# A change to a kernel

A Trainium2 kernel in raw Bass for eight cores. Each change is traced through the code before it is run; then its result is given, and at the end why.

## The inputs

From the reference program:

~~~python
kernel_name = 'mk_seq_preln_d1_jaxref_r4_9e2440'
~~~

The reference program's inputs, by name, type and shape, before any split over the cores:

~~~text
L0_attn_x: float32 [2, 1024, 512]
L0_attn_wq: float32 [512, 512]
L0_attn_wk: float32 [512, 128]
L0_attn_wv: float32 [512, 128]
L0_attn_wo: float32 [512, 512]
L0_ffn_gate_W_packed: int32 [4096, 256]
L0_ffn_gate_scales: float32 [4096, 16]
L0_ffn_up_W_packed: int32 [4096, 256]
L0_ffn_up_scales: float32 [4096, 16]
L0_ffn_down_W_packed: int32 [512, 2048]
L0_ffn_down_scales: float32 [512, 128]
~~~

## The kernel

This version passes the check below. Parts that the changes do not touch are left out, as marked.

~~~python
from contextlib import ExitStack
import concourse.bass as bass
import numpy as np
from concourse import mybir
F32 = mybir.dt.float32
F32R = mybir.dt.float32r
BF16 = mybir.dt.bfloat16
FP8 = mybir.dt.float8e5
I32 = mybir.dt.int32
U32 = mybir.dt.uint32
U8 = mybir.dt.uint8
ALU = mybir.AluOpType
ACT = mybir.ActivationFunctionType
AX_X = mybir.AxisListType.X
P = 128
CORES = 8
B, T, D = 2, 1024, 512
HEADS, KV_HEADS, HD = 16, 4, 32
REP = HEADS // KV_HEADS
KV = KV_HEADS * HD
MLP, QBLOCK = 4096, 32
DC = D // P
BANK = 512
EPS = 1e-5
MASKED = -1e30
GELU_C, GELU_A = 0.7978845608028654, 0.044715
SHARE = CORES // B
OWN = T // SHARE
OWN_TILES = OWN // P
# ... lines 30 to 44 stand in the diff
        def sem(name):
            return ctx.enter_context(nc.semaphore(name))
        def sems(prefix, names):
            return (sem(prefix + n) for n in names.split())
        def in_scope(scope):
            return lambda name, cols, dt=F32: scope.enter_context(nc.sbuf_tensor(name, [P, cols], dt))
        sb = in_scope(ctx)
        x_own = sb("x_own", OWN_TILES * D)
# ... lines 53 to 59 stand in the diff
        neg_mean = sb("neg_mean", TILES)
        var_eps = sb("var_eps", TILES)
        rstd = sb("rstd", TILES)
        minus_half = sb("minus_half", 1)
        neg_part = [sb(f"neg_part{r}", REP * OWN_TILES) for r in range(4)]
        neg_max = [sb(f"neg_max{r}", REP) for r in range(4)]
        max_parts = [sb(f"max_parts{r}", REP * 2, F32R) for r in range(4)]
        xn = [sb(f"xn{r}", D) for r in range(2)]
        lhs_hi = [sb(f"lhs_hi{r}", D, F32R) for r in range(2)]
        lhs_lo = [sb(f"lhs_lo{r}", D, F32R) for r in range(2)]
        attn = [sb(f"attn{r}", D) for r in range(OWN_TILES)]
# ... lines 71 to 73 left out
        signs = sb("signs", 3 * PADDED, U32)
        high_bits = sb("high_bits", 3 * PADDED, U32)
        values = [sb(f"values{r}", 2 * WORDS // 4, U32) for r in range(VALUES)]
        gu_s = [sb(f"gu_s{r}", D) for r in range(2)]
        dn_s = sb("dn_s", D)
        w32 = [sb(f"w32_{r}", 2 * D) for r in range(W_RING)]
# ... lines 80 to 86 stand in the diff
            q_stack = [q_stacks[u // 2][:, u % 2 * REP * P:(u % 2 + 1) * REP * P]
                       for u in range(OWN_TILES * KV_HEADS)]
            with ExitStack() as scope_a:
                sb = in_scope(scope_a)
                x_keys = sb("x_keys", KEY_TILES * D)
# ... lines 92 to 94 left out
                rope = sb("rope", TILES * ROPE_W)
# ... lines 96 to 99 left out
            with ExitStack() as scope_b:
                sb = in_scope(scope_b)
                wo_hi, wo_lo = sb("wo_hi", DC * D, F32R), sb("wo_lo", DC * D, F32R)
                with ExitStack() as scope_wo:
                    wo_raw = in_scope(scope_wo)("wo_raw", DC * D)
# ... lines 105 to 113 stand in the diff
        dn_hi = [sb(f"dn_hi{r}", 2 * D, F32R) for r in range(2)]
        dn_lo = [sb(f"dn_lo{r}", 2 * D, F32R) for r in range(2)]
        y_buf = [sb(f"y_buf{r}", 2 * OWN) for r in range(2)]
        act_hi = [sb(f"act_hi{r}", 2 * OWN, F32R) for r in range(2)]
        act_lo = [sb(f"act_lo{r}", 2 * OWN, F32R) for r in range(2)]
        psum = ctx.enter_context(nc.psum_tensor("psum", [P, 8 * BANK], F32))
        def bank(n, cols=BANK, at=0):
            return psum[:, n * BANK + at:n * BANK + at + cols]
        own_dma, rope_dma, mask_dma, wo_dma = sems("", "own_dma rope_dma mask_dma wo_dma")
        w_dma = [sem("w_kv_dma"), sem("w_q_dma")]
        keys_dma = [sem(f"keys_dma{n}") for n in range(KEY_TILES)]
        codes_dma = [sem(f"codes_dma{r}") for r in range(2)]
        gu_s_dma = [sem(f"gu_s_dma{r}") for r in range(2)]
# ... lines 127 to 143 stand in the diff
        d_gate, d_up, d_square, d_inner, d_tanh, d_gelu, d_y, d_y_hi, d_y_lo, d_down, d_sum, d_out = sems(
            "d_", "gate up square inner tanh gelu y y_hi y_lo down sum out")
        def wait(eng, semaphore, value):
            if value > 0:
                eng.wait_ge(semaphore, value)
        def f32(ap):
            return ap.bitcast(F32)
        def heads_of(ap, n):
            return ap.rearrange("p (h d) -> p h d", h=n)
# ... lines 153 to 155 left out
        tiles = [(False, n) for n in range(BEFORE_OWN)] + [(True, n) for n in range(OWN_TILES)] + [
            (False, n) for n in range(BEFORE_OWN, KEY_TILES)]
        def tile_at(i):
            return tiles[i] if 0 <= i < TILES else (None, None)
        def rows_of(own, n):
            return (x_own if own else x_keys)[:, n * D:(n + 1) * D]
        def rope_of(own, n):
            return (n if own else OWN_TILES + n) * ROPE_W
        def w_piece(buf, own):
            return buf[:, 0:DC * D] if own else buf[:, DC * D:DC * (D + 2 * KV)]
        def w_chunk(buf, own, c):
# ... lines 167 to 173 stand in the diff
        UNITS = OWN_TILES * KV_HEADS
        A_XN, A_XT, A_HI, A_LO, A_PROJ, A_ROPE, A_ROT, A_V = 0, 1, 1, 1, 2, 3, 3, 3
# ... lines 176 to 186 left out
        for u in range(UNITS):
            qt = unit(u)[0]
            parts, used = [], 0
            for kb in range(KEY_TILES // OWN_TILES * (qt + 1)):
                skip = max(0, STEP * (kb - KEY_TILES // OWN_TILES * qt))
                cols = REP * (P - skip)
                if used + cols > BANK:
                    chunks.append((u, tuple(parts)))
                    parts, used = [], 0
                parts.append((kb, skip, used))
                used += cols
            chunks.append((u, tuple(parts)))
        CHUNKS = len(chunks)
        FIRST = [min(j for j, (v, _) in enumerate(chunks) if v == u) for u in range(UNITS)]
        LAST = [max(j for j, (v, _) in enumerate(chunks) if v == u) for u in range(UNITS)]
        def chunk_cols(j):
# ... lines 203 to 209 stand in the diff
            piece_slot.insert(0, int(np.floor(at)))
            at -= 1 / RATES[unit(u)[0]]
        LEAD_B = -piece_slot[0]
        maxima_at = {FIRST[u] - LEAD_MAXIMA: u for u in range(UNITS)}
        C_AT, C_PROJ, C_X, C_XN, C_XT, C_LAST = 1, 3, 4, 5, 6, 7
        c_base = [LAST[(t + 1) * KV_HEADS - 1] + LAG_SCALED for t in range(OWN_TILES)]
        C_PARTS = [(0, 0, KV_HEADS, c_base[0]), (1, 0, 2, FIRST[UNITS - 1] - 1), (1, 2, 3, LAST[UNITS - 2] + LAG_SCALED),
                   (1, 3, 4, c_base[1])]
        def c_parts(j, lag):
            return [n for n, (_, _, _, at) in enumerate(C_PARTS) if at + lag == j]
# ... lines 220 to 234 left out
        items = []
        for j in SLOTS_B:
            items += [(j, "piece", n, (b_part_max, n + 1)) for n in pieces_at(j)]
            if j in maxima_at:
                items.append((j, "maxima", maxima_at[j], (b_mt_sb, maxima_at[j] + 1)))
            if j - LAG_OUT_PS in LAST:
# ... lines 241 to 247 stand in the diff
        free_banks = [(0, (a_xt_lo, TILES)), (1, (a_xt_lo, TILES)), (2, (a_rope, TILES - 1))]
        place_of, joined = {}, False
        for j, kind, n, free in items:
            if not joined and j + START_B >= SLOTS_A.stop:
                free_banks.insert(0, (7, (a_kt_sb, KEY_TILES)))
                joined = True
            place_of[kind, n] = free_banks.pop(0)
            if (kind, n) != ("c_proj", OWN_TILES - 1):
                free_banks.append((place_of[kind, n][0], free))
        def item_bank(kind, n):
# ... lines 258 to 271 stand in the diff
        def value_columns(q, m):
            return values[q % VALUES][:, m * 2 * P:(m + 1) * 2 * P].bitcast(FP8)
        def scale_columns(src, m):
            return src[:, m * 2 * P:(m + 1) * 2 * P].unsqueeze(1).broadcast_to([P, 4, 2 * P])
# ... lines 276 to 279 left out
        def weight_slot(q, m):
            return w32[weight_order(q, m) % W_RING]
# ... lines 282 to 287 left out
        GATE, UP, UNPACKED, GU_SCALES, DN_SCALES = (0, 1), 2, 3, 4, 5
        block = ctx.enter_context(nc.Block())
        @block.sync
        def _(sp):
# ... lines 292 to 301 left out
            sp.dma_start(mask_q[:], mask_q_in.bitcast(BF16)).then_inc(mask_dma, 16)
            sp.dma_start(mask_k[:], mask_k_in.bitcast(BF16)).then_inc(mask_dma, 16)
            for n in range(BEFORE_OWN, KEY_TILES):
                load_keys(n)
            sp.dma_start(dn_s[:], dn_scales_in).then_inc(dn_s_dma, 16)
# ... lines 307 to 316 stand in the diff
                    sp.wait_ge(a_k_parts, KEY_TILES)
                    sp.wait_ge(a_rope, TILES)
                    sp.dma_start(wo_raw[:].rearrange("p (c n) -> p c n", c=DC),
                                 wo_in.rearrange("(c p) n -> p c n", p=P)).then_inc(wo_dma, 16)
            for t in range(OWN_TILES):
                sp.wait_ge(d_out, t + 1)
                sp.dma_start(out[t * P:(t + 1) * P, :], rows_of(True, t)).then_inc(out_dma, 16)
            sp.wait_ge(out_dma, 16 * OWN_TILES)
        @block.gpsimd
        def _(pool):
            pool.memset(minus_half[:], -0.5).then_inc(pool_consts, 1)
            pool.memset(ident[:], 0.0).then_inc(pool_consts, 1)
            pool.memset(ident_bf[:], 0.0).then_inc(pool_consts, 1)
            for r in range(2):
                pool.memset(f32(k_parts[r][:].rearrange("p (g c) -> p g c", g=KV_HEADS)[:, :, 0:HD]), 0.0
# ... lines 332 to 340 stand in the diff
                            ).then_inc(pool_consts, 1)
            for m in (ident[:], ident_bf[:]):
                pool.affine_select(out=m, in_=m, compare_op=ALU.not_equal, fill=1.0, base=0,
# ... lines 344 to 351 stand in the diff
                                   ALU.add).then_inc(veps_sem, 1)
                pool.wait_ge(veps_sem, n + 1)
                pool.tensor_tensor(rstd[:, n:n + 1], var_eps[:, n:n + 1], minus_half[:],
                                   ALU.pow).then_inc(rstd_sem, 1)
            def phase_a(j):
                if j < TILES:
                    pool.wait_ge(a_mean, j + 1)
                    pool.tensor_scalar(neg_mean[:, j:j + 1], mean_var[:, 2 * j:2 * j + 1], -1.0, None,
                                       ALU.mult).then_inc(a_neg_mean, 1)
# ... lines 361 to 369 left out
                if own is not None:
                    r, heads = i % 2, HEADS if own else KV_HEADS
                    dst = q_nat[n] if own else k_nat[n % 2]
# ... lines 373 to 390 left out
            def maximum_parts(n):
                u, _, c = pieces[n]
                maximum = maxima_of(u)[:, :, 0]
                if c > 0:
                    maximum = neg_max[u % 4][:]
                    pool.wait_ge(b_max, u - KV_HEADS + 1)
                else:
                    pool.wait_ge(b_part_max, n + 1)
                wait(pool, b_mt_ps, u - 3)
# ... lines 400 to 402 left out
                pool.tensor_tensor(both[:, :, 1], maximum, f32(both[:, :, 0]), ALU.subtract).then_inc(b_max_parts, 1)
            def phase_b(j):
                if 0 <= (c := j - WO_AT - 1) < DC:
# ... lines 406 to 416 stand in the diff
                if (t := c_tile(j, C_X)) is not None:
                    inverse_deviation(t, c_mean, c_veps, c_rstd)
# ... lines 419 to 425 left out
            pool.wait_ge(c_xt_lo, OWN_TILES)
            for i in range(GROUPS):
# ... lines 428 to 434 left out
                pool.tensor_tensor(act_lo[i % 2][:], y_buf[i % 2][:], f32(act_hi[i % 2][:]),
                                   ALU.subtract).then_inc(d_y_lo, 1)
        @block.scalar
        def _(act):
# ... lines 439 to 441 left out
            def w_high(own, c):
                act.wait_ge(w_dma[own], 16 if own else 32)
                act.activation(w_chunk(w_hi, own, c), w_chunk(w_raw, own, c), ACT.Copy).then_inc(w_hi_done[own], 1)
            def phase_a(j):
                i = j - A_V
                own, n = tile_at(i)
                if own is False:
# ... lines 449 to 455 stand in the diff
                    act.activation(k_stack[:].rearrange("p (g t) -> p g t", g=KV_HEADS)[:, :, n * P:(n + 1) * P],
                                   bank(6 + n % 2).rearrange("p (g t) -> p g t", g=KV_HEADS),
                                   ACT.Copy).then_inc(a_kt_sb, 1)
                own, n = tile_at(j - A_K_HI)
                if own is False:
                    act.wait_ge(a_rotated, j - A_K_HI + 1)
                    wait(act, a_kt_ps, n - 1)
                    slots = k_parts[n % 2][:].rearrange("p (g s d) -> p g s d", g=KV_HEADS, s=4)
                    act.activation(slots[:, :, 1:3, :], heads_of(k_nat[n % 2][:], KV_HEADS).unsqueeze(2)
                                   .broadcast_to([P, KV_HEADS, 2, HD]), ACT.Copy).then_inc(a_k_hi, 1)
# ... lines 466 to 495 left out
            def scales(q):
                act.wait_ge(gu_s_dma[q % 2], 16 * (q // 2 + 1))
                wait(act, w_full, weight_order(q - 1, 1) + 1)
                act.activation(bank(GU_SCALES), gu_s[q % 2][:], ACT.Copy, scale=CODE_SCALE).then_inc(s_scale, 1)
            def weight_high(q, m):
                act.wait_ge(w_full, weight_order(q, m) + 1)
                wait_part_free(act, q, m)
                act.activation(high_part(q, m), weight_slot(q, m)[:], ACT.Copy).then_inc(w_hi_part, 1)
            def phase_b(j):
                if 0 <= (c := j - WO_AT) < DC:
                    act.wait_ge(wo_dma, 16)
                    act.activation(wo_chunk(wo_hi, c), wo_chunk(wo_raw, c), ACT.Copy).then_inc(wo_hi_done, 1)
                if j - 1 in maxima_at:
                    u = maxima_at[j - 1]
# ... lines 510 to 542 stand in the diff
                if j in SLOTS_A:
                    phase_a(j)
# ... lines 545 to 550 stand in the diff
                if i > 0:
                    weight_high(i, 2)
# ... lines 553 to 555 left out
                wait(act, d_y_lo, i - 1)
# ... lines 557 to 560 left out
                act.activation(y[:], y[:], ACT.Tanh, scale=GELU_C * GELU_A).then_inc(d_tanh, 1)
# ... lines 562 to 569 left out
        def _(dve):
# ... lines 571 to 575 left out
            def phase_a(j):
# ... lines 577 to 585 left out
                if own is not None:
                    r, heads = i % 2, HEADS if own else KV_HEADS
                    if i == 0:
                        dve.wait_ge(rope_dma, 16)
# ... lines 590 to 598 stand in the diff
                        last = dve.scalar_tensor_tensor(
                            heads_of(dst[:, 0:heads * HD], heads), heads_of(bank(2 + r, heads * HD), heads),
                            rstd[:, i:i + 1], rope[:, at:at + HD].unsqueeze(1).broadcast_to([P, heads, HD]),
                            ALU.mult, ALU.mult)
                    last.then_inc(a_rope, 1)
                i = j - A_LO
                if 0 <= i < TILES:
                    r = i % 2
                    dve.wait_ge(a_xt_hi, i + 1)
                    dve.tensor_tensor(lhs_lo[r][:], bank(r), f32(lhs_hi[r][:]), ALU.subtract).then_inc(a_xt_lo, 1)
# ... lines 609 to 616 left out
            def row_maximum(n):
                u, h, c = pieces[n]
                if h == 0 and c == 0:
                    wait(dve, b_max_parts, u - 3)
                dve.wait_ge(b_by_query, n + 1)
                dve.tensor_reduce(maxima_of(u)[:, h:h + 1, c], bank(item_bank("piece", n)).unsqueeze(1), axis=AX_X,
                                  op=ALU.max, negate=True).then_inc(b_part_max, 1)
            def unpacking(q):
                src = packed[q % 2][:].rearrange("p (m c) -> p m c", m=3)
# ... lines 626 to 640 stand in the diff
            def unpack_low(q):
                _, low, _, b3, s3, _ = unpacking(q)
                if q >= VALUES:
                    dve.wait_ge(w_full, weight_order(q - VALUES, 2) + 1)
# ... lines 645 to 661 left out
            def full_weights(q, m):
                k = weight_order(q, m)
                dve.wait_ge(s_values, q + 1)
# ... lines 665 to 682 stand in the diff
                for n in pieces_at(j - 1):
                    row_maximum(n)
                for n in pieces_at(j - 1):
                    u, _, c = pieces[n]
# ... lines 687 to 701 stand in the diff
                    wait(dve, b_scaled, u)
                    dve.reciprocal(inv_sum[:], sums[:, :, HD]).then_inc(b_inv, 1)
                    dve.wait_ge(b_inv, u + 1)
                    dve.tensor_tensor(dst, sums[:, :, 0:HD], inv, ALU.mult).then_inc(b_scaled, 1)
                for n in c_parts(j, C_AT):
                    t, _, at, cols = c_groups(n)
                    dve.wait_ge(c_at_hi, n + 1)
# ... lines 709 to 722 stand in the diff
                    dst, hi = (b[:].rearrange("p (c t) -> p c t", c=DC)[:, :, t * P:(t + 1) * P]
                               for b in (xt_lo, xt_hi))
                    dve.tensor_tensor(dst, bank(item_bank("c_xt", t)).rearrange("p (c t) -> p c t", c=DC), f32(hi),
                                      ALU.subtract).then_inc(c_xt_lo, 1)
# ... lines 727 to 735 left out
            for i in range(GROUPS):
# ... lines 737 to 746 left out
                dve.scalar_tensor_tensor(y[:], y[:], 1.0 / GELU_A, gate, ALU.add, ALU.mult).then_inc(d_inner, 1)
# ... lines 748 to 752 left out
                dve.scalar_tensor_tensor(y[:], y[:], 1.0, gate, ALU.add, ALU.mult).then_inc(d_gelu, 1)
                if i + 3 < GROUPS:
                    unpack_high(i + 3)
                dve.wait_ge(d_gelu, i + 1)
                dve.wait_ge(d_up, i + 1)
# ... lines 758 to 770 stand in the diff
                    if lhs_low_done and k == 2 * len(chunks):
                        pe.wait_ge(*lhs_low_done)
                    mm = pe.matmul(dst, lhs(a, c), rhs(b, c), start=k == 0 and c == 0,
                                   stop=k == len(passes) - 1 and c == DC - 1)
                return mm
            def phase_a(j):
                own, n = tile_at(j - A_KT)
                if own is False:
                    pe.wait_ge(a_k_parts, n + 1)
                    wait(pe, a_kt_sb, n - 1)
                    for g in range(KV_HEADS):
                        mm = pe.matmul(bank(6 + n % 2, P, g * P), k_parts[n % 2][:, g * P:(g + 1) * P], ident_r[:],
# ... lines 783 to 785 left out
                if 0 <= i < TILES:
# ... lines 787 to 789 left out
                    for c in range(DC):
                        tr = pe.transpose(bank(r, P, c * P), xn[r][:, c * P:(c + 1) * P], ident[:])
# ... lines 792 to 794 left out
                if own is not None:
                    r, cols = i % 2, D if own else 2 * KV
# ... lines 797 to 811 left out
            def scores_by_query(n):
# ... lines 813 to 819 left out
                mm = pe.matmul(dst, q_stack[u][:, h * P:(h + 1) * P],
                               k_stack[:, g * T + c * BANK:g * T + (c + 1) * BANK], start=True, stop=not diagonal)
                if diagonal:
                    mm = pe.matmul(dst, ident_bf[:], mask_q[:], start=False, stop=True)
                mm.then_inc(b_by_query, 1)
            def scores_by_key(j):
                u, parts = chunks[j]
                qt, g = unit(u)
# ... lines 828 to 830 left out
                for kb, skip, before in parts:
                    n = REP * (P - skip)
                    dst = bank(3 + j % 2, n, before)
                    diagonal = kb >= KEY_TILES // OWN_TILES * qt
                    mm = pe.matmul(dst.rearrange("p (h q) -> p h q", h=REP),
# ... lines 836 to 838 left out
                    if diagonal:
                        mm = pe.matmul(dst.rearrange("p (h q) -> p h q", h=REP)[:, :, 0:STEP], ident_bf[:],
                                       mask_k[:].rearrange("p (h q) -> p h q", h=REP), start=False, stop=True)
                mm.then_inc(b_by_key, 1)
# ... lines 843 to 860 stand in the diff
                    pe.wait_ge(mask_dma, 32)
                if j == 0:
                    pe.wait_ge(a_rope, TILES)
                    for half in b_qt_sb:
                        pe.wait_ge(half, PAIRS)
                    pe.wait_ge(a_kt_sb, KEY_TILES)
# ... lines 867 to 870 left out
                if j in maxima_at:
# ... lines 872 to 874 left out
                    for h in range(REP):
                        mm = pe.matmul(bank(item_bank("maxima", u), P, h * P)[0:2, :],
                                       max_parts[u % 4][:, 2 * h:2 * h + 2], ident_r[:], start=True, stop=True)
                    mm.then_inc(b_mt_ps, 1)
                if 0 <= j - LAG_PV < CHUNKS:
                    values_product(j - LAG_PV)
                if j - LAG_OUT_PS in LAST:
                    u = LAST.index(j - LAG_OUT_PS)
# ... lines 883 to 891 stand in the diff
                    wait_item_bank(pe, "c_at", n)
                    for c in groups:
                        tr = pe.transpose(bank(item_bank("c_at", n), P, c * P), attn[t][:, c * P:(c + 1) * P],
                                          ident[:])
                    tr.then_inc(c_at_ps, 1)
                for n in c_parts(j, C_PROJ):
                    t, groups, _, _ = c_groups(n)
                    pe.wait_ge(wo_lo_done, DC)
                    pe.wait_ge(c_at_hi, n + 1)
                    if groups[0] == 0:
                        wait_item_bank(pe, "c_proj", t)
                    mm = split_product(bank(item_bank("c_proj", t)),
# ... lines 904 to 906 left out
                    if groups[-1] == KV_HEADS - 1:
                        mm.then_inc(c_proj, 1)
                        if t == OWN_TILES - 1:
                            keep_warm(WARM_NORM)
                if (t := c_tile(j, C_XT)) is not None:
                    pe.wait_ge(c_xn, t + 1)
                    wait_item_bank(pe, "c_xt", t)
                    for c in range(DC):
                        tr = pe.transpose(bank(item_bank("c_xt", t), P, c * P), xn[t][:, c::DC], ident[:])
# ... lines 916 to 922 stand in the diff
                if j >= FIRST_B:
                    phase_b(j - START_B)
            pe.wait_ge(c_xt_lo, OWN_TILES)
            def gate_up(i):
                for m, done in ((0, d_gate), (1, d_up)):
                    pe.wait_ge(w_lo_part, weight_order(i, m) + 1)
                    if m == 0:
                        wait(pe, d_gelu, i - 1)
                    else:
                        wait(pe, d_y, i)
                    for e in range(2):
                        mm = split_product(
# ... lines 935 to 940 left out
            def down(i):
                pe.wait_ge(w_lo_part, weight_order(i, 2) + 1)
                pe.wait_ge(d_y_lo, i + 1)
                for t in range(OWN_TILES):
                    for e in range(2):
                        for k, (a, b) in enumerate(((0, 0), (0, 1), (1, 0))):
                            mm = pe.matmul(
# ... lines 948 to 972 left out
    codes, scales = [], []
# ... lines 974 to 987 left out
    for core in range(CORES):
# ... lines 989 to 991 left out
        mask_q = np.where(np.arange(BANK)[None, :] > own[:, None], np.float32(MASKED), np.float32(0))
# ... lines 993 to 995 left out
            "mask_q": bfloat16_bits(mask_q), "mask_k": bfloat16_bits(np.tile(mask_k, (1, REP)))})
# ... lines 997 to 1007 left out
    for core in range(CORES):
        result[core // SHARE, core % SHARE::SHARE] = r.results[core]["out"]
    return result
~~~

## The check

Each version is built for the chip and then run in the instruction-level simulator with its race detector on. The run must end, and the outputs must be finite and agree with the reference within bounds. A version can fail by a data race, a semaphore race, a deadlock, NaN or inf, wrong values, a read of memory that it has not written, or a refusal by the build. The simulator fills memory that was never written with NaN and refuses most reads of bytes that still belong to an earlier tile. The race detector takes semaphore waits and drains, with what follows from them, as order. Queue order serves between TensorE's matmuls and transposes, except in the row-tile case below; on another engine it does not order a compute instruction's write after an earlier compute instruction's read, whatever the distance. It also counts as data races, when nothing orders them, two engines on one PSUM bank and 32-partition quadrant, reads included; two matmuls from different row tiles of one tiling mode into one bank and quadrant; and two Pool instructions in which different Q7 cores both read or both write the same 16 partitions, the cores being counted from each operand's start partition. A wait on an engine's compute instruction covers its earlier compute instructions. Most reads of SBUF or PSUM bytes last written under another tensor's name are refused, padding included.

## Change 1, to the kernel above

~~~diff
--- before.py
+++ after.py
@@ -30,15 +30,14 @@
 KEY_TILES = T // P
 TILES = OWN_TILES + KEY_TILES
 STEP = P // SHARE
-VW = 2 * HD + 2
-JOINED = HD + 2
+VW, HALF_P = HD + 2, P // 2
 ROPE_W = 2 * HD
 GROUPS = QBLOCK // 2
 WORDS = 3 * D
 QUARTER = P // (D // QBLOCK)
 CODE_SCALE = float(2 ** 14)
 PADDED = P + 2
-W_RING, W_EARLY, W_AHEAD, VALUES, SBUF_SCALED = 3, 2, 2, 3, 1
+W_RING, W_EARLY, W_AHEAD, VALUES = 3, 2, 2, 3
 def block_kernel(nc, x_own_in, x_keys_in, wq_in, wk_in, wv_in, wo_in, rope_in, mask_q_in, mask_k_in, codes_in,
                  gu_scales_in, dn_scales_in, out):
     with ExitStack() as ctx:
@@ -53,7 +52,6 @@
         ident = sb("ident", P)
         ident_r = sb("ident_r", P, F32R)
         ident_bf = sb("ident_bf", P, BF16)
-        join = sb("join", JOINED)
         mask_q, mask_k = sb("mask_q", BANK, BF16), sb("mask_k", REP * STEP, BF16)
         stats = sb("stats", 2 * 6)
         mean_var = sb("mean_var", TILES * 2)
@@ -80,7 +78,7 @@
         with ExitStack() as scope_ab:
             sb = in_scope(scope_ab)
             q_nat = [sb(f"q_nat{r}", D) for r in range(OWN_TILES)]
-            v_parts = sb("v_parts", KV_HEADS * KEY_TILES * VW, F32R)
+            v_parts = sb("v_parts", KV_HEADS * KEY_TILES * HALF_P)
             k_stack = sb("k_stack", KV_HEADS * T, F32R)
             q_parts = [sb(f"q_parts{r}", 2 * REP * 4 * HD, F32R) for r in range(2)]
             q_stacks = [sb(f"q_stacks{n}", 2 * REP * P, F32R) for n in range(OWN_TILES * KV_HEADS // 2)]
@@ -105,9 +103,7 @@
                 gu_hi = [sb(f"gu_hi{r}", 4 * D, F32R) for r in range(2)]
                 gu_lo = [sb(f"gu_lo{r}", 4 * D, F32R) for r in range(2)]
                 probs = [sb(f"probs{r}", BANK) for r in range(4)]
-                probs_hi = [sb(f"probs_hi{r}", BANK, F32R) for r in range(4)]
-                probs_lo = [sb(f"probs_lo{r}", BANK, F32R) for r in range(4)]
-                out_t = [sb(f"out_t{r}", BANK) for r in range(2)]
+                out_t = [sb(f"out_t{r}", 2 * P) for r in range(2)]
                 inv_sum = sb("inv_sum", REP)
                 xt_hi, xt_lo = sb("xt_hi", DC * OWN, F32R), sb("xt_lo", DC * OWN, F32R)
         sb = in_scope(ctx)
@@ -127,17 +123,17 @@
         dn_s_dma, out_dma = sems("", "dn_s_dma out_dma")
         w_hi_done, w_lo_done = ([sem(f"w_{part}_{n}_done") for n in ("kv", "q")] for part in ("hi", "lo"))
         pool_consts, wo_hi_done, wo_lo_done = sems("", "pool_consts wo_hi_done wo_lo_done")
-        a_stats, a_mean, a_neg_mean, a_veps, a_rstd, a_xn, a_xt_ps, a_xt_hi, a_xt_lo, a_proj, a_v_hi, a_rope, \
+        a_stats, a_mean, a_neg_mean, a_veps, a_rstd, a_xn, a_xt_ps, a_xt_hi, a_xt_lo, a_proj, a_v, a_rope, \
             a_rotated, a_k_hi, a_k_parts, a_kt_ps, a_kt_sb = sems(
-                "a_", "stats mean neg_mean veps rstd xn xt_ps xt_hi xt_lo proj v_hi rope "
+                "a_", "stats mean neg_mean veps rstd xn xt_ps xt_hi xt_lo proj v rope "
                       "rotated k_hi k_parts kt_ps kt_sb")
         b_q_hi, b_q_parts, b_qt_ps, b_by_query, b_part_max, b_max, b_max_hi, b_max_parts, b_mt_ps, b_mt_sb, \
-            b_by_key, b_exp, b_hi, b_lo, b_pv, b_out_sb, b_out_ps, b_inv, b_scaled = sems(
-                "b_", "q_hi q_parts qt_ps by_query part_max max max_hi max_parts mt_ps mt_sb by_key exp hi lo pv "
-                      "out_sb out_ps inv scaled")
+            b_by_key, b_exp, b_pv, b_out_sb, b_out_ps, b_inv, b_scaled = sems(
+                "b_", "q_hi q_parts qt_ps by_query part_max max max_hi max_parts mt_ps mt_sb by_key exp pv out_sb "
+                      "out_ps inv scaled")
         b_qt_sb = [sem(f"b_qt_sb{r}") for r in range(2)]
-        c_at_ps, c_at_hi, c_at_lo, c_proj, c_x, c_stats, c_mean, c_veps, c_rstd, c_xn, c_xt_ps, c_xt_hi, c_xt_lo = sems(
-            "c_", "at_ps at_hi at_lo proj x stats mean veps rstd xn xt_ps xt_hi xt_lo")
+        c_at_ps, c_at_hi, c_at_lo, c_proj, c_x, c_kept, c_stats, c_mean, c_veps, c_rstd, c_xn, c_xt_ps, c_xt_hi, c_xt_lo = sems(
+            "c_", "at_ps at_hi at_lo proj x kept stats mean veps rstd xn xt_ps xt_hi xt_lo")
         s_packed, s_low_bits, s_low, s_high_bits, s_values, s_scale, s_dn_scale = sems(
             "s_", "packed low_bits low high_bits values scale dn_scale")
         w_full, w_hi_part, w_lo_part = sems("w_", "full hi_part lo_part")
@@ -167,7 +163,7 @@
             cols = D if own else 2 * KV
             return w_piece(buf, own)[:, c * cols:(c + 1) * cols]
         def v_part(t, at, cols):
-            return v_parts[:].rearrange("p (g t c) -> p g t c", g=KV_HEADS, c=VW)[:, :, t, at:at + cols]
+            return v_parts[:].rearrange("p (g t c) -> p g t c", g=KV_HEADS, c=HALF_P)[:, :, t, at:at + cols]
         def queries_of(pair):
             qt, g = unit(2 * pair)
             return heads_of(q_nat[qt][:, g * P:(g + 2) * P], 2 * REP)
@@ -203,7 +199,7 @@
             kb, skip, before = chunks[j][1][-1]
             return before + REP * (P - skip)
         pieces = [(u, h, c) for u in range(UNITS) for h in range(REP) for c in range(unit(u)[0] + 1)]
-        LEAD_MAXIMA, LAG_PV, LAG_OUT_SB, LAG_OUT_PS, LAG_SCALED = 2, 3, 4, 5, 6
+        LEAD_MAXIMA, LAG_PV, LAG_OUT_SB, LAG_OUT_PS, LAG_SCALED = 2, 2, 3, 4, 5
         RATES = (3, 1.143)
         piece_slot, at = [], FIRST[-1] - LEAD_MAXIMA - 2 + 1e-6
         for u, _, _ in reversed(pieces):
@@ -241,7 +237,7 @@
                 u = LAST.index(j - LAG_OUT_PS)
                 items.append((j, "out", u, (b_scaled, u + 1)))
             items += [(j, "c_at", n, (c_at_lo, n + 1)) for n in c_parts(j, C_AT)]
-            items += [(j, "c_proj", C_PARTS[n][0], (c_x, C_PARTS[n][0] + 1)) for n in c_parts(j, C_PROJ)
+            items += [(j, "c_proj", C_PARTS[n][0], (c_kept, C_PARTS[n][0] + 1)) for n in c_parts(j, C_PROJ)
                       if C_PARTS[n][1] == 0]
             if (t := c_tile(j, C_XT)) is not None:
                 items.append((j, "c_xt", t, (c_xt_lo, t + 1)))
@@ -258,14 +254,12 @@
             return place_of[kind, n][0]
         def wait_item_bank(eng, kind, n):
             eng.wait_ge(*place_of[kind, n][1])
-        PACK_AT = {-4: 0, -3: 1, c_base[-1] + C_AT: 2, c_base[-1] + C_PROJ: 3}
-        UNPACK_AT = {6: 0, CHUNKS + 1: 1, c_base[-1] + C_LAST: 2}
-        SCALES_AT = CHUNKS + 1
-        W_FULL_AT = {16: (0, 0), 22: (0, 1), CHUNKS + 2: (1, 0), c_base[-1] + C_AT + 1: (1, 1),
-                     c_base[-1] + C_XN: (0, 2)}
+        PACK_AT = {-4: 0, -3: 1, 20: 2, c_base[-1] + C_PROJ: 3}
+        UNPACK_AT = {5: 0, 14: 1, 25: 2}
+        W_FULL_AT = {12: (0, 0), 17: (0, 1), 22: (1, 0), 27: (1, 1), 32: (0, 2)}
         W_HI_PART_AT = {s + 1: v for s, v in W_FULL_AT.items()}
         W_LO_PART_AT = {s + 2: v for s, v in W_FULL_AT.items()}
-        WARM_START, WARM_NORM, WARM_SPLIT = 8, 30, 12
+        WARM_START, WARM_NORM, WARM_SPLIT = 8, 14, 6
         WO_AT = 6
         def wo_chunk(buf, c):
             return buf[:, c * D:(c + 1) * D]
@@ -307,10 +301,10 @@
             for q in range(GROUPS):
                 wait(sp, s_packed, q - 1)
                 sp.dma_start(codes[q % 2][:], codes_in[q]).then_inc(codes_dma[q % 2], 16)
-                if 0 <= q - 2 < SBUF_SCALED:
+                if 0 <= q - 2 < W_EARLY:
                     sp.wait_ge(w_full, weight_order(q - 2, 1) + 1)
                 else:
-                    wait(sp, s_scale, q - 2 - SBUF_SCALED + 1)
+                    wait(sp, s_scale, q - 2 - W_EARLY + 1)
                 sp.dma_start(gu_s[q % 2][:], gu_scales_in[q]).then_inc(gu_s_dma[q % 2], 16)
                 if q == 1:
                     sp.wait_ge(a_kt_sb, KEY_TILES)
@@ -332,9 +326,9 @@
                             ).then_inc(pool_consts, 1)
                 pool.memset(f32(q_parts[r][:].rearrange("p (h c) -> p h c", h=2 * REP)[:, :, 0:HD]), 0.0
                             ).then_inc(pool_consts, 1)
-            ones = v_parts[:].rearrange("p (b c) -> p b c", c=VW)
-            pool.memset(f32(ones[:, :, 2 * HD:2 * HD + 1]), 1.0).then_inc(pool_consts, 1)
-            pool.memset(f32(ones[:, :, 2 * HD + 1:VW]), 0.0).then_inc(pool_consts, 1)
+            ones = v_parts[:].rearrange("p (b c) -> p b c", c=HALF_P)
+            pool.memset(ones[:, :, HD:HD + 1], 1.0).then_inc(pool_consts, 1)
+            pool.memset(ones[:, :, HD + 1:HALF_P], 0.0).then_inc(pool_consts, 1)
             pool.wait_ge(pool_consts, 9)
             for r in range(2):
                 pool.memset(f32(k_parts[r][:].rearrange("p (g c) -> p g c", g=KV_HEADS)[:, :, 0:2]), 1.0
@@ -344,8 +338,6 @@
                                    pattern=[[-1, P]], channel_multiplier=1).then_inc(pool_consts, 1)
             pool.wait_ge(pool_consts, 13)
             pool.tensor_copy(ident_r[:], ident[:]).then_inc(pool_consts, 1)
-            pool.tensor_tensor(join[:, 0:HD], ident[:, 0:HD], ident[:, HD:2 * HD], ALU.add).then_inc(pool_consts, 1)
-            pool.tensor_copy(join[:, HD:JOINED], ident[:, 2 * HD:VW]).then_inc(pool_consts, 1)
             def inverse_deviation(n, mean_sem, veps_sem, rstd_sem):
                 pool.wait_ge(mean_sem, n + 1)
                 pool.tensor_scalar(var_eps[:, n:n + 1], mean_var[:, 2 * n + 1:2 * n + 2], EPS, None,
@@ -406,11 +398,6 @@
                     pool.wait_ge(wo_hi_done, c + 1)
                     pool.tensor_tensor(wo_chunk(wo_lo, c), wo_chunk(wo_raw, c), f32(wo_chunk(wo_hi, c)),
                                        ALU.subtract).then_inc(wo_lo_done, 1)
-                if 0 <= j - 2 < CHUNKS:
-                    n, r = chunk_cols(j - 2), (j - 2) % 4
-                    pool.wait_ge(b_hi, j - 1)
-                    pool.tensor_tensor(probs_lo[r][:, 0:n], probs[r][:, 0:n], f32(probs_hi[r][:, 0:n]),
-                                       ALU.subtract).then_inc(b_lo, 1)
                 for n in pieces_at(j - 1):
                     if last_piece(n):
                         maximum_parts(n)
@@ -449,7 +436,7 @@
                     act.wait_ge(a_rstd, i + 1)
                     act.wait_ge(a_proj, i + 1)
                     act.activation(v_part(n, 0, HD), heads_of(bank(2 + i % 2, KV, KV), KV_HEADS),
-                                   ACT.Copy, scale=rstd[:, i:i + 1]).then_inc(a_v_hi, 1)
+                                   ACT.Copy, scale=rstd[:, i:i + 1]).then_inc(a_v, 1)
                 own, n = tile_at(j - A_KT_SB)
                 if own is False:
                     act.wait_ge(a_kt_ps, n + 1)
@@ -510,33 +497,30 @@
                     act.wait_ge(b_mt_ps, u + 1)
                     act.activation(q_stack[u][0:2, :], bank(item_bank("maxima", u))[0:2, :],
                                    ACT.Copy).then_inc(b_mt_sb, 1)
-                if 0 <= j - 1 < CHUNKS:
-                    n, r = chunk_cols(j - 1), (j - 1) % 4
-                    act.wait_ge(b_exp, j)
-                    wait(act, b_pv, j - 4)
-                    act.activation(probs_hi[r][:, 0:n], probs[r][:, 0:n], ACT.Copy).then_inc(b_hi, 1)
                 if 0 <= j < CHUNKS:
                     n = chunk_cols(j)
                     act.wait_ge(b_by_key, j + 1)
-                    wait(act, b_lo, j - 3)
+                    wait(act, b_pv, j - 3)
                     act.activation(probs[j % 4][:, 0:n], bank(3 + j % 2, n), ACT.Exp).then_inc(b_exp, 1)
+                if j - LAG_OUT_SB in LAST:
+                    u = LAST.index(j - LAG_OUT_SB)
+                    act.wait_ge(b_pv, LAST[u] + 1)
+                    wait(act, b_out_ps, u - 1)
+                    act.activation(out_t[u % 2][:], bank(5 + u % 2, 2 * P), ACT.Copy).then_inc(b_out_sb, 1)
                 for n in c_parts(j, C_AT):
                     t, _, at, cols = c_groups(n)
                     act.wait_ge(c_at_ps, n + 1)
                     act.activation(lhs_hi[t][:, at:at + cols], bank(item_bank("c_at", n), cols, at),
                                    ACT.Copy).then_inc(c_at_hi, 1)
                 if (t := c_tile(j, C_XT)) is not None:
+                    act.wait_ge(c_xn, t + 1)
+                    act.activation(rows_of(True, t), bank(item_bank("c_proj", t)), ACT.Copy).then_inc(c_kept, 1)
                     act.wait_ge(c_xt_ps, t + 1)
                     act.activation(xt_hi[:].rearrange("p (c t) -> p c t", c=DC)[:, :, t * P:(t + 1) * P],
                                    bank(item_bank("c_xt", t)).rearrange("p (c t) -> p c t", c=DC),
                                    ACT.Copy).then_inc(c_xt_hi, 1)
                 if j in PACK_AT:
                     pack(PACK_AT[j])
-                if j == SCALES_AT:
-                    scales(1)
-                    act.wait_ge(dn_s_dma, 16)
-                    act.wait_ge(b_out_sb, UNITS - 1)
-                    act.activation(bank(DN_SCALES), dn_s[:], ACT.Copy, scale=CODE_SCALE).then_inc(s_dn_scale, 1)
                 if j in W_HI_PART_AT:
                     weight_high(*W_HI_PART_AT[j])
             for j in SLOTS:
@@ -545,6 +529,8 @@
                 if j >= FIRST_B:
                     phase_b(j - START_B)
             act.wait_ge(c_xt_lo, OWN_TILES)
+            act.wait_ge(dn_s_dma, 16)
+            act.activation(bank(DN_SCALES), dn_s[:], ACT.Copy, scale=CODE_SCALE).then_inc(s_dn_scale, 1)
             scales(W_AHEAD)
             for i in range(GROUPS):
                 y = y_buf[i % 2]
@@ -590,9 +576,7 @@
                     dve.wait_ge(a_rstd, i + 1)
                     dve.wait_ge(a_proj, i + 1)
                     if not own:
-                        dve.wait_ge(a_v_hi, n + 1)
-                        dve.scalar_tensor_tensor(v_part(n, HD, HD), heads_of(bank(2 + r, KV, KV), KV_HEADS),
-                                                 rstd[:, i:i + 1], f32(v_part(n, 0, HD)), ALU.mult, ALU.subtract)
+                        dve.wait_ge(a_v, n + 1)
                     wait(dve, a_rotated, i - 1)
                     for which, dst in enumerate((by_cos[r], by_sin[r])):
                         at = rope_of(own, n) + which * HD
@@ -626,15 +610,13 @@
                 low, high = (values[q % VALUES][:].rearrange("p (m n c) -> p m n c", m=3, n=2)[:, :, n]
                              for n in range(2))
                 b3, s3, h3 = (t[:].rearrange("p (m c) -> p m c", m=3)[:, :, 0:P] for t in (bits, signs, high_bits))
-                if q >= SBUF_SCALED:
+                if q > W_EARLY:
                     s3 = h3 = bank(UNPACKED, WORDS // 4).bitcast(U32).rearrange("p (m c) -> p m c", m=3)
                 return src, low, high, b3, s3, h3
             def unpack_low_bits(q):
                 src, _, _, b3, s3, _ = unpacking(q)
                 dve.wait_ge(s_packed, q + 1)
                 wait(dve, s_values, q)
-                if q == SBUF_SCALED:
-                    dve.wait_ge(b_exp, CHUNKS)
                 dve.tensor_scalar(s3, src, 4, 0x80808080, ALU.logical_shift_left, ALU.bitwise_and)
                 dve.tensor_scalar(b3, src, 1, 0x0E0E0E0E, ALU.logical_shift_left,
                                   ALU.bitwise_and).then_inc(s_low_bits, 1)
@@ -665,18 +647,24 @@
                 wait(dve, w_lo_part, k - W_RING + 1)
                 values4 = value_columns(q, m).rearrange("p (n c) -> p n c", n=4)
                 dst = weight_slot(q, m)[:].rearrange("p (n c) -> p n c", n=4)
-                if m == 2:
+                if (q, m) == (0, 2):
+                    dve.wait_ge(dn_s_dma, 16)
+                    dve.scalar_tensor_tensor(
+                        weight_slot(q, m)[:].rearrange("p (n c) -> p n c", n=2),
+                        value_columns(q, m).rearrange("p (n c) -> p n c", n=2), CODE_SCALE,
+                        dn_s[:].unsqueeze(1).broadcast_to([P, 2, D]), ALU.mult, ALU.mult).then_inc(w_full, 1)
+                elif m == 2:
                     dve.wait_ge(s_dn_scale, 1)
                     dve.tensor_tensor(
                         weight_slot(q, m)[:].rearrange("p (n c) -> p n c", n=2),
                         value_columns(q, m).rearrange("p (n c) -> p n c", n=2),
                         bank(DN_SCALES).unsqueeze(1).broadcast_to([P, 2, D]), ALU.mult).then_inc(w_full, 1)
-                elif q < SBUF_SCALED:
+                elif q < W_EARLY:
                     dve.wait_ge(gu_s_dma[q % 2], 16)
                     dve.scalar_tensor_tensor(dst, values4, CODE_SCALE, scale_columns(gu_s[q % 2], m), ALU.mult,
                                              ALU.mult).then_inc(w_full, 1)
                 else:
-                    dve.wait_ge(s_scale, q - SBUF_SCALED + 1)
+                    dve.wait_ge(s_scale, q - W_EARLY + 1)
                     dve.tensor_tensor(dst, values4, scale_columns(bank(GU_SCALES), m),
                                       ALU.mult).then_inc(w_full, 1)
             def phase_b(j):
@@ -687,15 +675,10 @@
                     if last_piece(n) and c > 0:
                         dve.wait_ge(b_part_max, n + 1)
                         dve.tensor_reduce(neg_max[u % 4][:], maxima_of(u), axis=AX_X, op=ALU.min).then_inc(b_max, 1)
-                if j - LAG_OUT_SB in LAST:
-                    u = LAST.index(j - LAG_OUT_SB)
-                    dve.wait_ge(b_pv, LAST[u] + 1)
-                    wait(dve, b_out_ps, u - 1)
-                    dve.tensor_copy(out_t[u % 2][0:VW, :], bank(5 + u % 2)[0:VW, :]).then_inc(b_out_sb, 1)
                 if j - LAG_SCALED in LAST:
                     u = LAST.index(j - LAG_SCALED)
                     qt, g = unit(u)
-                    sums = bank(item_bank("out", u), REP * JOINED).rearrange("p (h c) -> p h c", h=REP)
+                    sums = bank(item_bank("out", u), REP * VW).rearrange("p (h c) -> p h c", h=REP)
                     inv = inv_sum[:].unsqueeze(2).broadcast_to([P, REP, HD])
                     dst = heads_of(attn[qt][:, g * P:(g + 1) * P], REP)
                     dve.wait_ge(b_out_ps, u + 1)
@@ -709,14 +692,14 @@
                     dve.tensor_tensor(lhs_lo[t][:, at:at + cols], bank(item_bank("c_at", n), cols, at),
                                       f32(lhs_hi[t][:, at:at + cols]), ALU.subtract).then_inc(c_at_lo, 1)
                 if (t := c_tile(j, C_X)) is not None:
-                    x = rows_of(True, t)
+                    x = bank(item_bank("c_proj", t))
                     dve.wait_ge(c_proj, t + 1)
-                    dve.tensor_tensor(x, x, bank(item_bank("c_proj", t)), ALU.add).then_inc(c_x, 1)
+                    dve.tensor_tensor(x, rows_of(True, t), x, ALU.add).then_inc(c_x, 1)
                     dve.wait_ge(c_x, t + 1)
                     moments(x, t, c_stats, c_mean)
                 if (t := c_tile(j, C_XN)) is not None:
                     dve.wait_ge(c_rstd, t + 1)
-                    dve.tensor_scalar(xn[t][:], rows_of(True, t), mean_var[:, 2 * t:2 * t + 1], rstd[:, t:t + 1],
+                    dve.tensor_scalar(xn[t][:], bank(item_bank("c_proj", t)), mean_var[:, 2 * t:2 * t + 1], rstd[:, t:t + 1],
                                       ALU.subtract, ALU.mult).then_inc(c_xn, 1)
                 if (t := c_tile(j, C_LAST)) is not None:
                     dve.wait_ge(c_xt_hi, t + 1)
@@ -758,13 +741,14 @@
                 dve.scalar_tensor_tensor(y[:], y[:], 0.5, up, ALU.mult, ALU.mult).then_inc(d_y, 1)
             for t in range(OWN_TILES):
                 dve.wait_ge(d_sum, t + 1)
+                dve.wait_ge(c_kept, t + 1)
                 dve.tensor_tensor(rows_of(True, t), rows_of(True, t), bank(6 + t), ALU.add).then_inc(d_out, 1)
         @block.tensor
         def _(pe):
-            pe.wait_ge(pool_consts, 16)
+            pe.wait_ge(pool_consts, 14)
             def keep_warm(n):
                 for _ in range(n):
-                    pe.matmul(bank(6, P), ident_r[:], ident_r[:], start=True, stop=True)
+                    pe.matmul(bank(6), ident_bf[:], mask_q[:], start=True, stop=True)
             def split_product(dst, lhs, rhs, lhs_low_done=None, chunks=range(DC)):
                 passes = [(0, b, c) for c in chunks for b in range(2)] + [(1, 0, c) for c in chunks]
                 for k, (a, b, c) in enumerate(passes):
@@ -843,18 +827,18 @@
             def values_product(j):
                 u, parts = chunks[j]
                 g = unit(u)[1]
-                acc = bank(5 + u % 2)[0:VW, :].rearrange("p (h q) -> p h q", h=REP)
+                acc = bank(5 + u % 2, 2 * P).rearrange("p (h q) -> p h q", h=2)
                 if j == FIRST[u]:
                     wait(pe, b_out_sb, u - 1)
-                pe.wait_ge(b_lo, j + 1)
+                pe.wait_ge(b_exp, j + 1)
                 for kb, skip, before in parts:
                     n = REP * (P - skip)
-                    at = (g * KEY_TILES + kb) * VW
-                    for k, part in enumerate((probs_hi, probs_lo)):
-                        mm = pe.matmul(acc[:, :, skip:], v_parts[:, at:at + VW],
-                                       part[j % 4][:, before:before + n].rearrange("p (h q) -> p h q", h=REP),
-                                       start=kb == 0 and k == 0,
-                                       stop=j == LAST[u] and (kb, skip, before) == parts[-1] and k == 1)
+                    at = (g * KEY_TILES + kb) * HALF_P
+                    heads = probs[j % 4][:, before:before + n].rearrange("p (h q) -> p h q", h=REP)
+                    for half in range(2):
+                        mm = pe.matmul(acc[half * HALF_P:(half + 1) * HALF_P, :, skip:], v_parts[:, at:at + HALF_P],
+                                       heads[:, 2 * half:2 * half + 2, :], start=kb == 0,
+                                       stop=j == LAST[u] and (kb, skip, before) == parts[-1])
                 mm.then_inc(b_pv, 1)
             def phase_b(j):
                 if j == -LEAD_B:
@@ -883,9 +867,11 @@
                     pe.wait_ge(b_out_sb, u + 1)
                     wait_item_bank(pe, "out", u)
                     for h in range(REP):
-                        mm = pe.matmul(bank(item_bank("out", u), JOINED, h * JOINED),
-                                       out_t[u % 2][0:VW, h * P:(h + 1) * P], join[0:VW, :], start=True, stop=True)
-                    mm.then_inc(b_out_ps, 1)
+                        at = h // 2 * HALF_P
+                        tr = pe.transpose(bank(item_bank("out", u), VW, h * VW),
+                                          out_t[u % 2][at:at + VW, h % 2 * P:(h % 2 + 1) * P],
+                                          ident[at:at + VW, at:at + VW])
+                    tr.then_inc(b_out_ps, 1)
                 for n in c_parts(j, C_AT):
                     t, groups, _, _ = c_groups(n)
                     pe.wait_ge(b_scaled, t * KV_HEADS + groups[-1] + 1)
@@ -916,7 +902,6 @@
                     tr.then_inc(c_xt_ps, 1)
                     if t == OWN_TILES - 1:
                         keep_warm(WARM_SPLIT)
-            keep_warm(WARM_START)
             for j in SLOTS:
                 if j in SLOTS_A:
                     phase_a(j)
~~~

### Trace

1. The diff, in order.
- Constants: `VW` 66 → 34, new `HALF_P` = 64; `JOINED` and `SBUF_SCALED` go.
- `join`, `probs_hi` and `probs_lo` go; `v_parts` becomes plain F32 in blocks of 64; `out_t` shrinks to 256 columns.
- Semaphores: `a_v_hi` becomes `a_v`; `b_hi` and `b_lo` go; `c_kept` is added.
- Lags become 2, 3, 4, 5; `c_proj` items are freed by `c_kept`; the pack, unpack and full-weight slots move.
- SP: the threshold for scale loads becomes `W_EARLY`.
- Pool: `ones` and zero memsets on the new blocks; the two `join` instructions and the `probs_lo` subtraction go.
- ACT: the `probs_hi` copy goes, the evacuation to `out_t` comes in, `c_kept` copies are added, and `s_dn_scale` moves after the slots.
- DVE: the low part of V goes, the unpack target changes, a (0, 2) weight path is added, and the residual sum stays in PSUM.
- PE: the `pool_consts` wait is 14; `keep_warm` uses `mask_q`; `values_product` runs in two column halves; the output step becomes four transposes.

2. `pool_consts`. Increments: 3 for `minus_half`, `ident` and `ident_bf`; 2 × 2 in the loop gives 7; the two `ones` memsets give 9, which is the value of `wait_ge(pool_consts, 9)`. Two 1.0 memsets make 11, two `affine_select` make 13, and the `ident_r` copy makes 14. `pe.wait_ge(pool_consts, 14)` matches and covers `ident`, which the new transposes read.

3. Who writes `v_parts`? ACT writes columns 0 to 31 (`v_part(n, 0, HD)`), Pool writes column 32 with 1.0 and 33 to 63 with 0.0. All 64 columns of each block are written. The PE reads them behind `pool_consts` 14 and, for V, behind `a_rope, TILES` at j = 0: `dve.wait_ge(a_v, n + 1)` stands before the `a_rope` increment, so the ACT writes are covered.

4. `values_product`. For u = 0, `acc` is bank 5, [128, 2, 128]. Half 0 writes partitions 0–63, half 1 writes 64–127, each from `v_parts` [128, 64] and two heads [128, 2, 128 − skip]. Does the second `start` at kb = 0 wipe the first half? The Trainium skill on PSUM says the zero region is the bank times the quadrants written: quadrants 0–1 against 2–3. The halves are disjoint, skip is 0 at kb = 0, so all 256 columns are started. These are column tiles with K = 128, which may share a bank on disjoint partitions. It closes.

5. `probs` reuse: exp(j) writes slot j % 4 and `wait(act, b_pv, j - 3)` demands chunks up to j − 4 done. At j = 4 that is `b_pv` ≥ 1, chunk 0. The PE runs chunk j − 4 in slot j − 2, so there is no cycle. The PE waits `b_exp, j + 1`.

6. Evacuation: for u, ACT waits `b_pv, LAST[u] + 1` at slot LAST + 3, and the product runs on PE at LAST + 2. `wait(act, b_out_ps, u - 1)` protects `out_t[u % 2]`. `wait(pe, b_out_sb, u - 1)` protects bank 5 + u % 2 before its next start. The copy covers [128, 256], all written in step 4.

7. The output step on PE:
`at = h // 2 * HALF_P`
`out_t[u % 2][at:at + VW, h % 2 * P:(h % 2 + 1) * P]`, `ident[at:at + VW, at:at + VW]`
By hand: h = 0 and h = 1 have at = 0, partitions 0–33; h = 2 and h = 3 have at = 64, partitions 64–97. Outputs are [128, 34] at columns 0, 34, 68 and 102 of one bank, `item_bank("out", u)`. Shapes are right, and the diagonal block of `ident` is an identity in both cases.

8. Which array rows do these take? The contraction spans 34 partitions, more than 32 and at most 64, so it takes a 64-row tile: row position 0 for h = 0, 1 and row position 64 for h = 2, 3. The Trainium skill on TensorE ties the row of the tile to where the operands start in SBUF. Both groups have the same tiling (64 rows, 128 columns) and write all four quadrants of the same bank. Does anything order h = 1 before h = 2? The loop is printed whole: four `pe.transpose` calls, no wait or drain between them, and only the last carries `then_inc(b_out_ps, 1)`. Queue order is all there is, and the check does not accept it across row tiles. The Trainium skill on PSUM says two TensorE writes from different row tiles of one mode into one bank and quadrant raise a collision, or give silently wrong results when narrow. Disjoint columns do not help, since the rule goes by bank and quadrant. The replaced code contracted 66 partitions from 0, one full-height tile for every h, so it had no second row tile.

9. The fault repeats for each of the eight units and first occurs at slot LAST[0] + 4, on every schedule.

10. Residual path. DVE writes x into the `c_proj` bank after `c_proj`, then `moments` and `xn` read it there. ACT copies it to `rows_of(True, t)` only after `c_xn, t + 1`, so the two engines do not share the bank at once. DVE's read of `x_own` precedes `c_xn` and is covered. The last add waits `c_kept, t + 1`. Bank reuse by the gate matmuls is behind `c_xt_lo`, which follows `c_xt_hi`, which follows `c_kept` on ACT.

11. `keep_warm` reads `mask_q` only after `mask_dma, 32` at j = −LEAD_B, since the early call is removed. Bank 6 then holds unit 7's product, already evacuated: PE has waited `b_out_sb, 8`. No fault there.

12. Scales. Groups 0 and 1 scale from SBUF; group 2 needs `s_scale` ≥ 1, given by `scales(W_AHEAD)`. SP at q = 4 waits `s_scale` 1. The (0, 2) path waits `dn_s_dma` and reads `dn_s` directly. The s3/h3 scratch for q = 1 and 2 is now in SBUF, behind `s_values`. The ring order depends on `weight_order`, which is left out.

13. Weighing. The deadlock, bounds and value suspicions close in the printed lines. Step 8 stands, certain and early: transposes from row tiles 0 and 64 write one PSUM bank and quadrant with nothing between them. The forecast is that the race detector reports this PSUM conflict. The remaining doubt is how the simulator assigns a tiling mode to a 34-row transpose.

Verdict before the run: it fails with a data race (chance of passing: 9 in 100).

### Result

The version failed with a data race.

~~~text
PsumBankConflict: PSUM bank conflict (core 0): PE WRITE(psum) and the earlier PE WRITE(psum) both use PSUM bank 1, partitions 0-31, and nothing orders them: the earlier instruction is PE instruction #309 and engine PE is only synchronized with PE instructions through #298. PSUM collision: two Tensor Engine matmuls from different row tiles (stationary operands at SBUF partitions 0 and 64, tiling mode 64x128) write the same PSUM bank quadrant (partitions 0-127 and 0-127) without ordering. The PE array runs different row tiles of one tiling mode concurrently; on trn2 this is NRT error 1004 (PSUM_COLLISION) at 4 or more fp32 columns per matmul and silently wrong sums at 1-2 columns.
Prior Instruction I-2481 :  PE Matmult out=[dt.float32@psum_set+546:[[4096, 128], [1, 34]]] in=[dt.float32@ident_set:[[128, 34], [1, 34]], dt.float32@out_t0_set+128:[[256, 34], [1, 128]]] start_tensor_calc=True stop_tensor_calc=True is_transpose=True tile_size=(64, 128) tile_position=(0, 0) 
Current Instruction I-2482 :  PE Matmult out=[dt.float32@psum_set+580:[[4096, 128], [1, 34]]] in=[dt.float32@ident_set+8256:[[128, 34], [1, 34]], dt.float32@out_t0_set+16384:[[256, 34], [1, 128]]] start_tensor_calc=True stop_tensor_calc=True is_transpose=True tile_size=(64, 128) tile_position=(64, 0) 
~~~

## Trying a fix

Step 8 found the reported fault: #298 is the last PE instruction known to be ordered, #309 the earlier transpose I-2481, from row tile 0, and I-2482 comes from row tile 64; both write bank 1. A full-height contraction is one cure.
Rereading exposes a second slip. `dn_hi` and `dn_lo` are allocated after `scope_ab` closes, so they likely reuse its bytes from `q_nat` on. `dn_lo0` then spans columns 2048–3071, inside `v_parts` at 1024–3071. The change moves weight (0, 2) to slot 32, its low part to 34, while unit 7 still reads `v_parts`. Placing `q_parts` first puts dead bytes there.

~~~diff
--- before.py
+++ after.py
@@ -79,7 +79,7 @@
             sb = in_scope(scope_ab)
             q_nat = [sb(f"q_nat{r}", D) for r in range(OWN_TILES)]
+            q_parts = [sb(f"q_parts{r}", 2 * REP * 4 * HD, F32R) for r in range(2)]
             v_parts = sb("v_parts", KV_HEADS * KEY_TILES * HALF_P)
             k_stack = sb("k_stack", KV_HEADS * T, F32R)
-            q_parts = [sb(f"q_parts{r}", 2 * REP * 4 * HD, F32R) for r in range(2)]
             q_stacks = [sb(f"q_stacks{n}", 2 * REP * P, F32R) for n in range(OWN_TILES * KV_HEADS // 2)]
             q_stack = [q_stacks[u // 2][:, u % 2 * REP * P:(u % 2 + 1) * REP * P]
@@ -869,8 +869,8 @@
                     for h in range(REP):
                         at = h // 2 * HALF_P
-                        tr = pe.transpose(bank(item_bank("out", u), VW, h * VW),
-                                          out_t[u % 2][at:at + VW, h % 2 * P:(h % 2 + 1) * P],
-                                          ident[at:at + VW, at:at + VW])
-                    tr.then_inc(b_out_ps, 1)
+                        mm = pe.matmul(bank(item_bank("out", u), VW, h * VW),
+                                       out_t[u % 2][:, h % 2 * P:(h % 2 + 1) * P], ident[:, at:at + VW],
+                                       start=True, stop=True)
+                    mm.then_inc(b_out_ps, 1)
                 for n in c_parts(j, C_AT):
                     t, groups, _, _ = c_groups(n)
~~~

Each output matmul now contracts all 128 partitions of `out_t`, which are all written and finite, and `ident[:, at:at + VW]` selects the wanted 34 rows. No second row tile remains, and the output shape and count stay. Moving `q_parts` keeps the space total; its reads end before the first `scores_by_key`, which the later waits follow. Left-out weight helpers and waits, and the early (0, 2) path, are the main remaining risk. Chance of passing: 72 in 100.

The patched version passed the check.

The pass confirms that full-height contractions close the reported conflict; the patched version was not run on a chip. They cure it, giving up the short transposes for matmuls over 128 partitions. The `q_parts` move was not tested alone and rests on left-out helpers, so neither that fault nor its mend is proven. "While unit 7 still reads `v_parts`" is false for slot 34: its products run in slots 35 to 41.

## Why change 1 failed

The deciding rule, from the Trainium skill's page on PSUM, is that TensorE writes from different row tiles of one tiling mode must not meet in one bank and quadrant without something that orders them. Before the change each head contracted `out_t[u % 2][0:VW, ...]`, 66 partitions from 0, so there was no second row tile. A chip would be harmed: the page measured error 1004 at 4 or more fp32 columns per matmul, and here there are 34.

The trace in hindsight. Step 8 decided it, for the right cause; steps 7 and 9 supplied the partitions and the slot. The doubt in step 13 about the tiling mode is settled: the message prints 64x128.

Step 13's "The deadlock, bounds and value suspicions close in the printed lines" is broader than the steps support. No step tested `32: (0, 2)`, a slot inside the 40 chunks (4 × 3 + 4 × 7), although `dn_hi` and `dn_lo` are allocated after `scope_ab` and so may reuse bytes of its tensors, `v_parts` among them, while those are still needed. `high_part` and `wait_part_free` are left out, so the printed lines do not settle this. The pass of the patched version does not settle it either, since both hunks ran together. Step 12 left the ring order open because `weight_order` is unprinted.

To carry over. When a change shortens a TensorE contraction to 64 partitions or fewer and starts operands at different partitions, check whether outputs from different row tiles share a PSUM bank and quadrant with no wait between them; disjoint columns and queue order do not protect them.
